# A change to a kernel

A Trainium2 kernel in raw Bass. Each change is traced through the code before it is run; then its result is given, and at the end why.

## The inputs

From the reference program:

~~~python
kernel_name = 'mk_sandwich_d1_jaxref_r8_5f4898'
~~~

The reference program's inputs, by name, type and shape:

~~~text
L0_attn_hidden_states: float32 [8, 256, 256]
L0_attn_in_proj_w: float32 [10304, 256]
L0_attn_conv_w: float32 [6144, 4]
L0_attn_conv_b: float32 [6144]
L0_attn_dt_bias: float32 [64]
L0_attn_A_log: float32 [64]
L0_attn_D: float32 [64]
L0_attn_norm_w: float32 [4096]
L0_attn_out_proj_w: float32 [256, 4096]
L0_ffn_gate_w: float32 [8, 256]
L0_ffn_expert_fc1: float32 [8, 176, 256]
L0_ffn_expert_fc2: float32 [8, 176, 256]
L0_ffn_expert_proj: float32 [8, 256, 176]
L0_ffn_shared_fc1: float32 [704, 256]
L0_ffn_shared_fc2: float32 [704, 256]
L0_ffn_shared_proj: float32 [256, 704]
L0_ffn_shared_gate_w: float32 [1, 256]
~~~

## The kernel

This version passes the check below. Parts that the changes do not touch are left out, as marked.

~~~python
import concourse.bass as bass
# ... lines 2 to 8 stand in the diff
    AX = mybir.AxisListType
    NBATCH, SEQ, HID = 8, 256, 256
    TOK = NBATCH * SEQ
    TILES = TOK // 128
    KH = HID // 128
    GROUPS, HPG, P = 8, 8, 64
    HEADS = GROUPS * HPG
    CT = HPG * P // 128
    CONVT = CT + 2
    TAPS = 4
    PAIRS = NBATCH // 2
# ... lines 20 to 26 stand in the diff
    CROWS = PARTS * ROUTES
    CHUNKS = TOK // UT
# ... lines 29 to 36 stand in the diff
            return outer.enter_context(nc.semaphore(name))
        def need(eng, s, value):
            if isinstance(value, int) and value <= 0:
                return
            eng.wait_ge(s, value)
        cs_parts = nc.dram_tensor("cs_parts", (GROUPS, LROWS, NBATCH * BLK * 128), bf16, kind="Internal").ap()
        def make_sb(stack):
            return lambda name, shape, dt: stack.enter_context(nc.sbuf_tensor(name, shape, dt))
        sb = make_sb(outer)
        PS = outer.enter_context(nc.psum_tensor("PS", [128, 8, 512], fp32))
        xnT_hi = sb("xnT_hi", [128, KH, TOK], f32r)
        xnT_lo = sb("xnT_lo", [128, KH, TOK], f32r)
        outT = sb("outT", [128, KH, TOK], fp32)
# ... lines 50 to 53 left out
        sb = make_sb(mamba)
        dt_sb = sb("dt_sb", [128, TILES, GROUPS, HPG], fp32)
        wraw = sb("wraw", [128, KH * CONVT * 128], fp32)
        praw = sb("praw", [128, NPAR], fp32)
        wx_hi = sb("wx_hi", [128, KH, CONVT * 128], f32r)
        wx_lo = sb("wx_lo", [128, KH, CONVT * 128], f32r)
        wz_hi = sb("wz_hi", [128, KH, CT * 128], f32r)
        wz_lo = sb("wz_lo", [128, KH, CT * 128], f32r)
# ... lines 62 to 70 stand in the diff
        s0 = ExitStack()
        sb = make_sb(s0)
# ... lines 73 to 78 left out
        alog = sb("alog", [128, HEADS], fp32)
# ... lines 80 to 82 left out
        std = sb("std", [128, TILES], fp32)
        rstd = sb("rstd", [128, TILES], fp32)
# ... lines 85 to 90 stand in the diff
        s_x0 = [sem(f"s0_x{i}") for i in range(4)]
        s_c0 = sem("s0_const_in")
# ... lines 93 to 109 left out
        s_ms = sem("s0_memset")
        QT = TILES // 4
        with nc.Block() as block:
            @block.sync
            def _(sp):
                for i in range(4):
# ... lines 116 to 122 stand in the diff
                sp.dma_start(wraw[:, :], wx_d[0, :, :]).then_inc(s_raw, 16)
                sp.wait_ge(s_p, PARTS)
                for i in range(PARTS):
                    for g in range(GROUPS):
                        sp.dma_start(cs_parts[g, HPG * i:HPG * i + HPG, :],
                                     csp[i][HPG * g:HPG * g + HPG, :]).then_inc(s_scr, 16)
                sp.wait_ge(s_scr, 16 * PARTS * GROUPS)
            @block.gpsimd
# ... lines 131 to 137 stand in the diff
            def _(dve):
                for i in range(4):
                    dve.wait_ge(s_x0[i], 16)
                    for t in range(QT * i, QT * i + QT):
                        ins = dve.bn_stats(st[:, t, :], x_v[:, t, :])
                    ins.then_inc(s_stat, 1)
                    dve.wait_ge(s_stat, 2 * i + 1)
                    for t in range(QT * i, QT * i + QT):
                        ins = dve.bn_aggr(mv[:, t, :], st[:, t, :])
                    ins.then_inc(s_stat, 1)
                for i in range(4):
# ... lines 149 to 151 left out
                    dve.wait_ge(s_rstd, i + 1)
                    for t in range(a, b):
# ... lines 154 to 162 stand in the diff
                for n in range(4 * KH):
                    i, k = n // KH, n % KH
                    dve.wait_ge(s_hi0, n + 1)
                    dve.tensor_tensor(xnT_lo[:, k, 512 * i:512 * i + 512], PS[:, n, :],
# ... lines 167 to 170 left out
                dve.tensor_tensor(v[:, :].rearrange("p (t h) -> p t h", h=HEADS),
                                  PS[:, 0:2, :].rearrange("p b (t h) -> p (b t) h", h=HEADS),
                                  dtb[:, :].unsqueeze(1).to_broadcast([128, TILES, HEADS]), ALU.add).then_inc(s_v, 1)
                dve.wait_ge(s_a, 2)
                dve.tensor_scalar(w[:, :], e[:, :], 1.0, None, ALU.add).then_inc(s_v, 1)
                dve.wait_ge(s_v, 2)
                dve.scalar_tensor_tensor(r[:, :], w[:, :], -1.0, e[:, :], ALU.add, ALU.subtract).then_inc(s_v, 1)
                dve.reciprocal(q[:, :], w[:, :]).then_inc(s_v, 1)
                dve.wait_ge(s_v, 4)
                dve.tensor_tensor(q[:, :], r[:, :], q[:, :], ALU.mult).then_inc(s_v, 1)
# ... lines 181 to 185 left out
                dve.scalar_tensor_tensor(dt_flat, v[:, :], 0.0, lnw[:, :], ALU.max, ALU.add).then_inc(s_v, 1)
                dve.wait_ge(s_v, 7)
                dve.wait_ge(s_a, 4)
                dve.scalar_tensor_tensor(r[:, :].rearrange("p (t h) -> p t h", h=HEADS),
                                         dt_flat.rearrange("p (t h) -> p t h", h=HEADS), -1.0,
                                         expA[:, :].unsqueeze(1).to_broadcast([128, TILES, HEADS]),
                                         ALU.mult, ALU.mult).then_inc(s_v, 1)
                psum = PS[0:HEADS, :, 0:BLK * 128]
                for i in range(PARTS - 1):
                    src = psum if i == 0 else csr[0][:, :].rearrange("p (b n) -> p b n", b=NBATCH)
# ... lines 196 to 199 left out
                    if i + 1 < PARTS - 1:
                        dve.wait_ge(s_r, i + 1)
            @block.scalar
            def _(act):
                act.wait_ge(s_ms, 1)
                for i in range(4):
# ... lines 206 to 212 stand in the diff
                    act.wait_ge(s_xt, n + 1)
                    act.activation(xnT_hi[:, k, 512 * i:512 * i + 512], PS[:, n, :], ACT.Copy).then_inc(s_hi0, 1)
# ... lines 215 to 218 left out
                act.activation(e[:, :], e[:, :], ACT.Exp, scale=-1.0).then_inc(s_a, 1)
                act.wait_ge(s_v, 2)
                act.activation(lnw[:, :], w[:, :], ACT.Ln).then_inc(s_a, 1)
                act.activation(expA[:, :], alog[:, :], ACT.Exp).then_inc(s_a, 1)
                act.wait_ge(s_cs, 1)
                act.activation(csp[0][:, :].rearrange("p (b n) -> p b n", b=NBATCH),
                               PS[0:HEADS, :, 0:BLK * 128], ACT.Copy).then_inc(s_p, 1)
                for i in range(1, PARTS):
                    act.wait_ge(s_r, i)
# ... lines 228 to 234 stand in the diff
                        for t in range(QT):
                            mm = pe.transpose(PS[:, KH * i + k, 128 * t:128 * t + 128],
                                              xn[:, QT * i + t, 128 * k:128 * k + 128], ident[:, :])
                        mm.then_inc(s_xt, 1)
                pe.wait_ge(s_wdt, 2)
                pe.wait_ge(s_lo0, 4 * KH)
                for t in range(TILES):
                    n = 0
                    for lhs, rhs in ((xnT_hi, wdt_hi), (xnT_hi, wdt_lo), (xnT_lo, wdt_hi)):
                        for k in range(KH):
                            mm = pe.matmul(PS[:, t // 8, HEADS * (t % 8):HEADS * (t % 8) + HEADS],
# ... lines 246 to 248 left out
                mm.then_inc(s_dtp, 1)
                pe.wait_ge(s_v, 8)
                dA = dtw[4]
                for b in range(NBATCH):
                    for blk, (c, m) in enumerate(((0, umask), (0, sufmask), (1, umask))):
                        t = 2 * b + c
                        mm = pe.matmul(PS[0:HEADS, b, 128 * blk:128 * blk + 128],
                                       dA[:, HEADS * t:HEADS * t + HEADS], m[:, :], start=True, stop=True)
                mm.then_inc(s_cs, 1)
        s0.close()
        sb = make_sb(mamba)
# ... lines 260 to 262 left out
        BC = sb("BC", [128, 2, 2, UT], fp32)
        acc = sb("acc", [128, 3, UT], fp32)
        xdt = sb("xdt", [128, 2, 2, HPG, P], fp32)
        M = sb("M", [128, 2, BLK, HPG, 128], fp32)
        cbm = sb("cbm", [128, BLK * 128], fp32)
        sz = sb("sz", [128, CT, UT], fp32)
# ... lines 269 to 271 left out
        g_hi = sb("g_hi", [128, CT, UT], f32r)
        g_lo = sb("g_lo", [128, CT, UT], f32r)
# ... lines 274 to 280 stand in the diff
        y_done, xdt_done, oacc_done = sem("y_done"), sem("xdt_done"), sem("proj_added")
        pa_done, pd_done = sem("conv_params_ready"), sem("skip_params_ready")
        ssq_link, gy_done, lo_done = sem("squares_added"), sem("gated_done"), sem("g_lo_done")
        wx_lo_done, wz_lo_done, wo_lo_done = sem("wx_lo_done"), sem("wz_lo_done"), sem("wo_lo_done")
# ... lines 285 to 290 stand in the diff
            body(0, False)
            with eng.Fori(1, GROUPS - 1) as g:
                body(g, False)
            body(GROUPS - 1, True)
        with nc.Block() as block:
            @block.sync
            def _(sp):
                def load_lr(g, q, b, bt):
# ... lines 299 to 309 stand in the diff
                sp.dma_start(wraw[:, 0:KH * CT * 128], wz_d[0, :, :]).then_inc(s_raw, 16)
                sp.wait_ge(wz_lo_done, CT)
                sp.dma_start(wraw[:, 0:CT * HID], wo_d[0, :, :]).then_inc(s_raw, 16)
                def body(g, last):
                    for q in range(PAIRS):
                        u = PAIRS * g + q
                        for b in range(2):
# ... lines 317 to 321 left out
                            if q == 1 and b == 0:
                                sp.wait_ge(wo_lo_done, CT * (g + 1))
                                sp.wait_ge(pd_done, g + 1)
                                sp.dma_start(praw[:, :], par_d[g + 1, :, :]).then_inc(s_par, 16)
                                sp.dma_start(wraw[:, :], wx_d[g + 1, :, :]).then_inc(s_raw, 16)
                            if q == 3 and b == 0:
                                sp.wait_ge(wx_lo_done, CONVT * (g + 2))
                                sp.dma_start(wraw[:, 0:KH * CT * 128], wz_d[g + 1, :, :]).then_inc(s_raw, 16)
                            if q == 3 and b == 1:
                                sp.wait_ge(wz_lo_done, CT * (g + 2))
                                sp.dma_start(wraw[:, 0:CT * HID], wo_d[g + 1, :, :]).then_inc(s_raw, 16)
                groups(sp, body)
            @block.tensor
            def _(pe):
                def in_proj(bank, whi, wlo, c0, q, s):
                    n = 0
                    for lhs, rhs in ((whi, xnT_hi), (whi, xnT_lo), (wlo, xnT_hi)):
                        for k in range(KH):
                            mm = pe.matmul(PS[:, bank, :], lhs[:, k, c0:c0 + 128], rhs[:, k, UT * q:UT * q + UT],
                                           start=(n == 0), stop=(n == 3 * KH - 1))
                            n += 1
                    mm.then_inc(s, 1)
# ... lines 344 to 378 stand in the diff
                    mm.then_inc(t_done, 1)
                def y_t(par, bt, half):
                    if half == 0:
                        pe.wait_ge(m_done, BLK * bt + BLK)
                        pe.wait_ge(xdt_done, 2 * bt + 2)
                    need(pe, y_done, 2 * bt + half)
                    for cc in range(2):
                        ct = 2 * half + cc
                        for c in range(2):
                            for s in range(2):
                                h = 2 * ct + s
                                lhs = xdt[:, par, c, h, :]
                                o = PS[P * s:P * s + P, 5, SEQ * cc + 128 * c:SEQ * cc + SEQ]
# ... lines 392 to 466 stand in the diff
                    n = CONVT * v + k
# ... lines 468 to 474 stand in the diff
                    act.wait_ge(conv_done, CONVT * v + k + 1)
                    if k < 2:
                        need(act, cb_done, 2 * v - 2)
                        dst = BC[:, vp, k, :]
                    else:
                        need(act, y_done, 4 * v - 5 + (k - 2) // 2)
                        dst = xT[:, vp, k - 2, :]
                    act.activation(dst, acc[:, k % 3, :], ACT.Silu).then_inc(xs_done, 1)
                def z_silu(u, ct):
# ... lines 484 to 495 stand in the diff
                    need(act, ssq_link, 2 * n - 2)
                    act.activation(y2[:, half, :, :], y[:, half, :, :], ACT.Square).then_inc(sq_done, 1)
# ... lines 498 to 504 stand in the diff
                    act.wait_ge(s_raw, 48 * g + 16)
                    need(act, a_done, CONVT * PAIRS * g - CONVT + k + 1)
                    act.activation(wx_hi[:, :, 128 * k:128 * k + 128], wraw_x[:, :, 128 * k:128 * k + 128],
                                   ACT.Copy).then_inc(wx_hi_done, 1)
                def split_z(g, ct):
                    act.wait_ge(s_raw, 48 * g + 32)
                    need(act, z_done, CT * PAIRS * g - CT + ct + 1)
                    act.activation(wz_hi[:, :, 128 * ct:128 * ct + 128], wraw_z[:, :, 128 * ct:128 * ct + 128],
                                   ACT.Copy).then_inc(wz_hi_done, 1)
# ... lines 514 to 520 stand in the diff
                    for ct in range(CT):
                        act.wait_ge(wo_scaled, CT * g + ct + 1)
                        act.activation(wo_hi[:, ct, :], wraw_o[:, ct, :], ACT.Copy).then_inc(wo_hi_done, 1)
                for k in range(CONVT):
                    split_x(0, k)
                for k in range(CONVT):
# ... lines 527 to 533 left out
                def body(g, last):
                    for q in range(PAIRS):
                        u = PAIRS * g + q
                        first = isinstance(u, int) and u == 0
# ... lines 538 to 593 stand in the diff
                groups(act, body)
                end = 2 * PAIRS * GROUPS
                for half in range(2):
                    square(end - 1, half)
                    gated_hi(PAIRS * GROUPS - 1, 1, end - 1, half)
            @block.vector
            def _(dve):
# ... lines 601 to 612 stand in the diff
                            dve.wait_ge(tap_link, 2 * n + i)
                        dve.scalar_tensor_tensor(dst[:, :, s:SEQ], src[:, :, 0:SEQ - s],
# ... lines 615 to 628 stand in the diff
                    dve.wait_ge(pd_done, g + 1)
                    need(dve, sq_done, n - 1)
                    need(dve, gy_done, n - 1)
                    for cc in range(2):
                        ct = 2 * half + cc
                        ins = dve.scalar_tensor_tensor(y[:, half, cc, :], xT[:, up, ct, SEQ * b:SEQ * b + SEQ],
                                                       par_d_sb[:, ct:ct + 1], PY[:, cc, :], ALU.mult, ALU.add)
                    ins.then_inc(y_done, 1)
                def scale_x(g, q, par, b, bt, c):
                    dve.wait_ge(t_done, 2 * bt + c + 1)
                    need(dve, yt_done, 2 * bt - 2)
                    t = 4 * q + 2 * b + c
# ... lines 641 to 652 stand in the diff
                    need(dve, conv_done, CONVT * PAIRS * g)
                    dve.tensor_copy(par_a[:, :], praw[:, 0:PA]).then_inc(pa_done, 1)
                def skip_params(g):
                    dve.wait_ge(s_par, 16 * g + 16)
                    need(dve, y_done, 4 * PAIRS * g)
# ... lines 658 to 661 left out
                def body(g, last):
                    for q in range(PAIRS):
                        u = PAIRS * g + q
                        first = isinstance(u, int) and u == 0
                        ahead = not (last and q == PAIRS - 1)
                        gv, v = (g + 1 if q == PAIRS - 1 else g), u + 1
                        up = q % 2
                        gy_, upy = (g if q else g - 1), 1 - up
                        bt = 2 * u
# ... lines 671 to 688 stand in the diff
                        bt = 2 * u + 1
# ... lines 690 to 715 stand in the diff
                    for half in range(2):
# ... lines 717 to 720 left out
                        pool.wait_ge(zs_done, CT * u + 2 * half + 2)
                        need(pool, hi_done, n - 1)
                        need(pool, lo_done, n - 1)
                        pool.tensor_tensor(gy[:, half, :, :], y[:, half, :, :], sz[:, cts, ts],
                                           ALU.mult).then_inc(gy_done, 1)
                        pool.wait_ge(sq_done, n + 1)
                        tok = ssq[:, UT * q + SEQ * b:UT * q + SEQ * b + SEQ]
                        for cc in range(2):
                            need(pool, ssq_link, 2 * n + cc)
                            pool.tensor_tensor(tok, tok, y2[:, half, cc, :], ALU.add).then_inc(ssq_link, 1)
# ... lines 731 to 733 left out
                def split_x(g, k):
                    pool.wait_ge(wx_hi_done, CONVT * g + k + 1)
# ... lines 736 to 772 left out
        sb = make_sb(outer)
# ... lines 774 to 776 left out
        f_hot = sb("f_hot", [CROWS, FT * 128], bf16)
# ... lines 778 to 784 left out
        sb = make_sb(s2)
        xo = sb("xo", [128, TILES, HID], fp32)
        ones = sb("ones", [128, 1], fp32)
# ... lines 788 to 792 left out
        tie = sb("tie", [128, E * E], fp32)
# ... lines 794 to 817 left out
        with nc.Block() as block:
# ... lines 819 to 831 left out
            def _(pe):
                pe.wait_ge(s_on, 1)
                for t in range(TILES):
                    mm = pe.matmul(PS[:, 7, t:t + 1], ssq[:, 128 * t:128 * t + 128], ones[:, :], start=True, stop=True)
# ... lines 836 to 993 left out
        sb = make_sb(s3)
# ... lines 995 to 1012 left out
        with nc.Block() as block:
# ... lines 1014 to 1033 left out
                def project(j, par, c):
                    pe.wait_ge(hlo_done, j + 1)
                    need(pe, fa_done, j)
                    for m in range(KH):
                        w0 = 512 + 128 * m
                        for n, (whl, hhl) in enumerate(((wf_hi, h_hi), (wf_hi, h_lo), (wf_lo, h_hi))):
                            mm = pe.matmul(PS[:, 6 + m, :], whl[:, par, w0:w0 + 128], hhl[:, c, :],
                                           start=(n == 0), stop=(n == 2))
                    mm.then_inc(p_done, 1)
# ... lines 1043 to 1083 left out
            def _(dve):
# ... lines 1085 to 1100 left out
                end = CHUNKS * FT
# ... lines 1102 to 1120 left out
        sb = make_sb(outer)
# ... lines 1122 to 1125 left out
        with nc.Block() as block:
            @block.tensor
            def _(pe):
                for t in range(TILES):
                    for k in range(KH):
                        mm = pe.transpose(PS[:, t // 2, HID * (t % 2) + 128 * k:HID * (t % 2) + 128 * k + 128],
# ... lines 1132 to 1135 left out
            def _(dve):
                for i in range(4):
                    a, b = QT * i, QT * i + QT
                    for t in range(a, b):
                        dve.wait_ge(s_tr4, t // 2 + 1)
                        ins = dve.bn_stats(st[:, t, :], tile_ps(t))
                    ins.then_inc(s_d4, 1)
                    dve.wait_ge(s_d4, 4 * i + 1)
                    for t in range(a, b):
                        ins = dve.bn_aggr(mv[:, t, :], st[:, t, :])
# ... lines 1146 to 1152 left out
                    dve.tensor_tensor(res[:, a:b, :], res[:, a:b, :], x1[:, a:b, :], ALU.add).then_inc(s_o4, 1)
# ... lines 1154 to 1164 left out
            def _(sp):
                for i in range(4):
                    a, b = QT * i, QT * i + QT
                    sp.wait_ge(s_o4, i + 1)
                    sp.dma_start(out_v[:, a:b, :], res[:, a:b, :]).then_inc(s_out, 16)
                sp.wait_ge(s_out, 16 * 4)
def kernel(L0_attn_hidden_states, L0_attn_in_proj_w, L0_attn_conv_w, L0_attn_conv_b, L0_attn_dt_bias,
# ... lines 1172 to 1178 left out
    G, CT, HID, INTER, GN, H = 8, 4, 256, 4096, 1024, 64
    E, F, FS, FT = 8, 176, 704, 17
# ... lines 1181 to 1194 left out
    par = np.concatenate([tiles(by_group(bcx(cw), 4), CT + 2), tiles(by_group(bcx(cb)), CT + 2),
# ... lines 1196 to 1201 left out
    wp = np.concatenate([a(L0_ffn_expert_proj).transpose(0, 2, 1).reshape(E * F, HID), a(L0_ffn_shared_proj).T, pad])
    wf = np.concatenate([w12, wp.reshape(FT, 128, HID)], axis=2)
    wg = np.concatenate([a(L0_ffn_gate_w), a(L0_ffn_shared_gate_w), np.zeros((1, HID), np.float32)])
    one = lambda v: np.asarray(v, np.float32)
    i, j = np.arange(128)[None, :], np.arange(128)[:, None]
    upper = one(j <= i)
# ... lines 1208 to 1220 stand in the diff
        v = np.ascontiguousarray(v)
        arrays[f"in_{name}"] = v
        aps.append(nc.dram_tensor(f"in_{name}", v.shape, mb.dt.from_np(v.dtype), kind="ExternalInput").ap())
    aps.append(nc.dram_tensor("out", x.shape, mb.dt.float32, kind="ExternalOutput").ap())
# ... lines 1225 to 1227 left out
~~~

## The check

Each version is built for the chip and then run in the instruction-level simulator with its race detector on. The run must end, and the outputs must be finite and agree with the reference within bounds. A version can fail by a data race, a semaphore race, a deadlock, NaN or inf, wrong values, a read of memory that it has not written, or a refusal by the build. The simulator fills memory that was never written with NaN and refuses most reads of bytes that still belong to an earlier tile.

## Change 1, to the kernel above

~~~diff
--- before.py
+++ after.py
@@ -2,7 +2,7 @@
 from concourse import mybir
 from contextlib import ExitStack
 def mamba_moe_sandwich_kernel(nc, x_d, wx_d, wz_d, wo_d, par_d, wdt_d, dtb_d, alog_d,
-                              wf_d, wg_d, sq_const_d, mask_d, tie_d, neg_hot_d, f_hot_d, out_d):
+                              wf_d, wg_d, sq_const_d, mask_d, tie_d, l_const_d, r_const_d, f_hot_d, out_d):
     fp32, f32r, bf16 = mybir.dt.float32, mybir.dt.float32r, mybir.dt.bfloat16
     ALU = mybir.AluOpType
     ACT = mybir.ActivationFunctionType
@@ -20,7 +20,8 @@
     UT = 2 * SEQ
     PARTS = 3
     LROWS = PARTS * HPG
-    DROWS = LROWS + PARTS
+    SUMS = LROWS + PARTS
+    DROWS = SUMS + 64
     INTER = HEADS * P
     E, ROUTES = 8, 9
     FT = 17
@@ -29,8 +30,10 @@
     EPS = 1e-5
     NPAR = CONVT * TAPS + CONVT + CT + CT
     PA = CONVT * TAPS + CONVT
-    ZBANK = (1, 0, 1, 0)
+    XBANK = (0, 1, 0, 7, 0, 1)
+    ZBANK = (7, 1, 7, 1)
     BLK = 3
+    BORDER = (0, 2, 1)
     outer = ExitStack()
     with outer:
         def sem(name):
@@ -62,9 +65,8 @@
         wo_hi = sb("wo_hi", [128, CT, HID], f32r)
         wo_lo = sb("wo_lo", [128, CT, HID], f32r)
         mask = sb("mask", [128, BLK * 128], fp32)
-        L = sb("L", [DROWS, 2, BLK * 128], bf16)
-        R = sb("R", [DROWS, 2, HPG, 256], bf16)
-        neg_hot = sb("neg_hot", [DROWS, HPG], fp32)
+        L = sb("L", [DROWS, 2, 2, BLK * 128], bf16)
+        R = sb("R", [DROWS, 2, 2, 2, HPG, 64], bf16)
         wraw_x = wraw[:, :].rearrange("p (k n) -> p k n", k=KH)
         wraw_z = wraw[:, 0:KH * CT * 128].rearrange("p (k n) -> p k n", k=KH)
         wraw_o = wraw[:, 0:CT * HID].rearrange("p (c n) -> p c n", c=CT)
@@ -85,6 +87,8 @@
         xn = sb("xn", [128, TILES, HID], fp32)
         dtw = [sb(f"dtw{i}", [128, TILES * HEADS], fp32) for i in range(6)]
         csr = [sb(f"csr{i}", [HEADS, NBATCH * BLK * 128], fp32) for i in range(2)]
+        l_const = sb("l_const", [DROWS, 2 * BLK * 128], fp32)
+        r_const = sb("r_const", [DROWS, HPG * 64], fp32)
         csp = [sb(f"csp{i}", [HEADS, NBATCH * BLK * 128], bf16) for i in range(PARTS)]
         x_v = outT[:, :, :].rearrange("p k t -> p (k t)").rearrange("p (t c) -> p t c", c=HID)
         xd_v = x_d.rearrange("(t p) c -> p t c", p=128)
@@ -116,7 +120,7 @@
                     sp.dma_start(x_v[:, QT * i:QT * i + QT, :], xd_v[:, QT * i:QT * i + QT, :]).then_inc(s_x0[i], 16)
                 for dst, src in ((ident, sq_const_d[:, 0:128]), (umask, sq_const_d[:, 128:256]),
                                  (sufmask, sq_const_d[:, 256:384]), (mask, mask_d), (dtb, dtb_d),
-                                 (alog, alog_d), (neg_hot, neg_hot_d)):
+                                 (alog, alog_d), (l_const, l_const_d), (r_const, r_const_d)):
                     sp.dma_start(dst[:, :], src).then_inc(s_c0, 16)
                 sp.dma_start(wdt_raw[:, :, :], wdt_d.rearrange("p (k n) -> p k n", k=KH)).then_inc(s_c0, 16)
                 sp.dma_start(praw[:, :], par_d[0, :, :]).then_inc(s_par, 16)
@@ -131,7 +135,12 @@
             def _(pool):
                 pool.memset(epsc[:, :], EPS).then_inc(s_ms, 1)
                 pool.memset(ssq[:, :], 0.0).then_inc(s_ms, 1)
-                pool.memset(L[:, :, :], 1.0).then_inc(s_ms, 1)
+                pool.wait_ge(s_c0, 16 * 9)
+                for b in range(2):
+                    pool.tensor_copy(L[:, b, :, :], l_const[:, :].rearrange("p (s n) -> p s n", s=2))
+                    for c in range(2):
+                        pool.tensor_copy(R[:, b, c, :, :, :].rearrange("p s h i -> p s (h i)"),
+                                         r_const[:, :].unsqueeze(1).to_broadcast([DROWS, 2, HPG * 64]))
                 pool.wait_ge(s_xn, 4)
                 pool.memset(outT[:, :, :], 0.0).then_inc(s_ms, 1)
             @block.vector
@@ -154,9 +163,6 @@
                         ins = dve.tensor_scalar(xn[:, t, :], x_v[:, t, :], mv[:, t, 0:1], rstd[:, t:t + 1],
                                                 ALU.subtract, ALU.mult)
                     ins.then_inc(s_xn, 1)
-                dve.wait_ge(s_c0, 16 * 8)
-                for i in range(2):
-                    dve.tensor_copy(R[:, i, :, :], neg_hot[:, :].unsqueeze(2).to_broadcast([DROWS, HPG, 256]))
                 dve.wait_ge(s_wdt, 1)
                 dve.tensor_tensor(wdt_lo[:, :, :], wdt_raw[:, :, :], wdt_hi[:, :, :].bitcast(fp32),
                                   ALU.subtract).then_inc(s_wdt, 1)
@@ -206,7 +212,7 @@
                     act.wait_ge(s_stat, 2 * i + 2)
                     act.activation(std[:, QT * i:QT * i + QT], mv[:, QT * i:QT * i + QT, 1], ACT.Sqrt,
                                    bias=epsc[:, 0:1]).then_inc(s_sqrt, 1)
-                act.wait_ge(s_c0, 16 * 8)
+                act.wait_ge(s_c0, 16 * 9)
                 act.activation(wdt_hi[:, :, :], wdt_raw[:, :, :], ACT.Copy).then_inc(s_wdt, 1)
                 for n in range(4 * KH):
                     i, k = n // KH, n % KH
@@ -228,7 +234,7 @@
                     act.activation(csp[i][:, :], csr[i - 1][:, :], ACT.Copy).then_inc(s_p, 1)
             @block.tensor
             def _(pe):
-                pe.wait_ge(s_c0, 16 * 8)
+                pe.wait_ge(s_c0, 16 * 9)
                 for i in range(4):
                     pe.wait_ge(s_xn, i + 1)
                     for k in range(KH):
@@ -274,7 +280,7 @@
         a_done, z_done, t_done, cb_done = sem("a_done"), sem("z_done"), sem("t_done"), sem("cb_done")
         d_done, yt_done, o_done = sem("decay_done"), sem("yT_done"), sem("proj_done")
         t0_done, xs_done, zs_done = sem("tap3_done"), sem("conv_silu_done"), sem("z_silu_done")
-        clamp_done, exp_done = sem("clamp_done"), sem("exp_done")
+        exp_done = sem("exp_done")
         sq_done, hi_done = sem("y_squared"), sem("g_hi_done")
         wx_hi_done, wz_hi_done, wo_hi_done, wo_scaled = sem("wx_hi_done"), sem("wz_hi_done"), sem("wo_hi_done"), sem("wo_scaled")
         cbm_done, conv_done, tap_link, m_done = sem("cb_masked"), sem("conv_done"), sem("tap_link"), sem("m_done")
@@ -285,6 +291,7 @@
         l_in = [sem(f"l_in{b}") for b in range(2)]
         r_in = [sem(f"r_in{b}") for b in range(2)]
         PT = PS[:, 4, :]
+        PO = PS[:, 6, :]
         PY = PS[:, 5, :].rearrange("p (c t) -> p c t", c=2)
         PD = PS[:, 2:4, :]
         def groups(eng, body):
@@ -299,11 +306,12 @@
                     need(sp, d_done, BLK * (bt - 2) + BLK)
                     n = 2 * q + b
                     src = cs_parts[g, :, BLK * 128 * n:BLK * 128 * n + BLK * 128]
-                    sp.dma_start(L[0:LROWS, b, :], src).then_inc(l_in[b], 16)
+                    sp.dma_start(L[0:LROWS, b, :, :], src.unsqueeze(1).to_broadcast([LROWS, 2, BLK * 128])).then_inc(l_in[b], 16)
                     rows = src.rearrange("(p h) t -> p h t", h=HPG)
                     for c in range(2):
-                        sp.dma_start(R[LROWS:DROWS, b, :, 128 * c:128 * c + 128],
-                                     rows[:, :, 256 * c:256 * c + 128]).then_inc(r_in[b], 16)
+                        for s in range(2):
+                            t = 256 * c + 64 * s
+                            sp.dma_start(R[LROWS:SUMS, b, c, s, :, :], rows[:, :, t:t + 64]).then_inc(r_in[b], 16)
                 load_lr(0, 0, 0, 0)
                 load_lr(0, 0, 1, 1)
                 sp.wait_ge(wx_lo_done, CONVT)
@@ -344,35 +352,36 @@
                 def conv_in(g, q, v, k, free):
                     need(pe, *free)
                     pe.wait_ge(wx_lo_done, CONVT * g + k + 1)
-                    in_proj(k % 2, wx_hi, wx_lo, 128 * k, q, a_done)
+                    in_proj(XBANK[k], wx_hi, wx_lo, 128 * k, q, a_done)
                 def z_in(g, q, u, ct, free):
                     need(pe, *free)
                     pe.wait_ge(wz_lo_done, CT * g + ct + 1)
                     in_proj(ZBANK[ct], wz_hi, wz_lo, 128 * ct, q, z_done)
                 def c_by_b(u, up, b, bt):
                     pe.wait_ge(xs_done, CONVT * u + 2)
-                    need(pe, xdt_done, 2 * bt)
+                    if b == 0:
+                        need(pe, oacc_done, KH * (u - 1))
+                    else:
+                        pe.wait_ge(cbm_done, bt)
                     t = SEQ * b
-                    pe.matmul(PT[:, 0:256], BC[:, up, 0, t:t + 128], BC[:, up, 1, t:t + 256],
+                    pe.matmul(PO[:, 0:256], BC[:, up, 0, t:t + 128], BC[:, up, 1, t:t + 256],
                               start=True, stop=True)
-                    pe.matmul(PT[:, 256:384], BC[:, up, 0, t + 128:t + 256], BC[:, up, 1, t + 128:t + 256],
+                    pe.matmul(PO[:, 256:384], BC[:, up, 0, t + 128:t + 256], BC[:, up, 1, t + 128:t + 256],
                               start=True, stop=True).then_inc(cb_done, 1)
-                def decay(u, b, bt, blk):
-                    if blk == 0:
+                def decay(u, b, bt, n):
+                    if n == 0:
                         pe.wait_ge(l_in[b], 16 * (u + 1))
-                        pe.wait_ge(r_in[b], 32 * (u + 1))
-                    need(pe, m_done, BLK * bt + blk)
-                    c = min(blk, 1)
-                    for hh in range(2):
-                        mm = pe.matmul(PS[:, 2 + hh, :], L[:, b, 128 * blk:128 * blk + 128],
-                                       R[:, b, 4 * hh:4 * hh + 4, 128 * c:128 * c + 128], start=True, stop=True)
+                        pe.wait_ge(r_in[b], 64 * (u + 1))
+                    need(pe, exp_done, BLK * bt + n)
+                    blk = BORDER[n]
+                    for s in range(2):
+                        mm = pe.matmul(PS[:, 2 + s, :], L[:, b, s, 128 * blk:128 * blk + 128],
+                                       R[:, b, min(blk, 1), s, :, :], start=True, stop=True)
                     mm.then_inc(d_done, 1)
                 def turn_x(u, up, b, bt, c):
                     if c == 0:
                         pe.wait_ge(xs_done, CONVT * u + CONVT)
-                        pe.wait_ge(cbm_done, bt + 1)
-                    else:
-                        pe.wait_ge(xdt_done, 2 * bt + 1)
+                    need(pe, xdt_done, 2 * bt + c)
                     t = SEQ * b + 128 * c
                     for ct in range(CT):
                         mm = pe.transpose(PT[:, 128 * ct:128 * ct + 128], xT[:, up, ct, t:t + 128], ident[:, :])
@@ -392,75 +401,76 @@
                                 rhs = M[:, par, 0:2, h, :] if c == 0 else M[:, par, 2, h, :]
                                 mm = pe.matmul(o, lhs, rhs, start=(c == 0), stop=(c == 1))
                     mm.then_inc(yt_done, 1)
-                def project(g, u, ct0):
-                    if ct0 == 0:
+                def project(g, u, m):
+                    if m == 0:
                         pe.wait_ge(lo_done, 4 * u + 4)
                         pe.wait_ge(wo_lo_done, CT * g + CT)
-                        need(pe, oacc_done, u)
-                    for ct in (ct0, ct0 + 1):
-                        for m in range(KH):
-                            for n, (lhs, rhs) in enumerate(((wo_hi, g_hi), (wo_hi, g_lo), (wo_lo, g_hi))):
-                                mm = pe.matmul(PS[:, 6 + m, :], lhs[:, ct, 128 * m:128 * m + 128], rhs[:, ct, :],
-                                               start=(ct == 0 and n == 0), stop=(ct == CT - 1 and n == 2))
-                    if ct0 == 2:
-                        mm.then_inc(o_done, 1)
+                        pe.wait_ge(cbm_done, min(2 * u + 4, 2 * PAIRS * GROUPS) if isinstance(u, int) else 2 * u + 4)
+                    else:
+                        pe.wait_ge(oacc_done, KH * u + m)
+                    for ct in range(CT):
+                        for n, (lhs, rhs) in enumerate(((wo_hi, g_hi), (wo_hi, g_lo), (wo_lo, g_hi))):
+                            mm = pe.matmul(PO, lhs[:, ct, 128 * m:128 * m + 128], rhs[:, ct, :],
+                                           start=(ct == 0 and n == 0), stop=(ct == CT - 1 and n == 2))
+                    mm.then_inc(o_done, 1)
                 def body(g, last):
                     for q in range(PAIRS):
                         u = PAIRS * g + q
                         first = isinstance(u, int) and u == 0
                         ahead = not (last and q == PAIRS - 1)
                         gv, qv, v = (g + 1 if q == PAIRS - 1 else g), (q + 1) % PAIRS, u + 1
+                        gu = g if q else g - 1
                         up = q % 2
                         bt = 2 * u
-                        done = lambda k, w: (conv_done, CONVT * w + k + 1)
-                        zdone = lambda ct: (zs_done, CT * u + ct + 1)
-                        if ahead:
-                            conv_in(gv, qv, v, 0, done(4, u))
+                        done = lambda w, k: (conv_done, CONVT * w + k + 1)
+                        zdone = lambda w, ct: (zs_done, CT * w + ct + 1)
                         c_by_b(u, up, 0, bt)
                         decay(u, 0, bt, 0)
+                        if ahead:
+                            conv_in(gv, qv, v, 0, done(u, 4))
+                        decay(u, 0, bt, 1)
                         if not first:
                             y_t(1, bt - 1, 0)
                         if ahead:
-                            conv_in(gv, qv, v, 1, done(5, u))
-                        decay(u, 0, bt, 1)
+                            conv_in(gv, qv, v, 1, done(u, 5) if first else zdone(u - 1, 3))
+                        decay(u, 0, bt, 2)
+                        turn_x(u, up, 0, bt, 0)
+                        z_in(g, q, u, 0, done(u, 3) if first else zdone(u - 1, 2))
                         if not first:
                             y_t(1, bt - 1, 1)
-                        turn_x(u, up, 0, bt, 0)
-                        decay(u, 0, bt, 2)
-                        if ahead:
-                            conv_in(gv, qv, v, 2, done(0, v))
+                        if ahead:
+                            conv_in(gv, qv, v, 2, done(v, 0))
                         turn_x(u, up, 0, bt, 1)
-                        z_in(g, q, u, 0, done(1, v) if ahead else done(5, u))
-                        z_in(g, q, u, 1, done(2, v) if ahead else done(4, u))
-                        z_in(g, q, u, 2, zdone(0))
-                        z_in(g, q, u, 3, zdone(1))
+                        z_in(g, q, u, 1, done(v, 1) if ahead else zdone(u - 1, 3))
                         bt = 2 * u + 1
-                        if ahead:
-                            conv_in(gv, qv, v, 3, zdone(2))
                         c_by_b(u, up, 1, bt)
                         decay(u, 1, bt, 0)
-                        if not first:
-                            project(g if q else g - 1, u - 1, 0)
-                        if ahead:
-                            conv_in(gv, qv, v, 4, zdone(3))
+                        if ahead:
+                            conv_in(gv, qv, v, 3, zdone(u, 0))
                         decay(u, 1, bt, 1)
                         if not first:
-                            project(g if q else g - 1, u - 1, 2)
+                            project(gu, u - 1, 0)
+                        if ahead:
+                            conv_in(gv, qv, v, 4, done(v, 2))
+                        decay(u, 1, bt, 2)
                         y_t(0, bt - 1, 0)
-                        decay(u, 1, bt, 2)
-                        if ahead:
-                            conv_in(gv, qv, v, 5, done(3, v))
+                        if not first:
+                            project(gu, u - 1, 1)
+                        if ahead:
+                            conv_in(gv, qv, v, 5, zdone(u, 1))
+                        turn_x(u, up, 1, bt, 0)
                         y_t(0, bt - 1, 1)
-                        turn_x(u, up, 1, bt, 0)
+                        z_in(g, q, u, 2, done(v, 3) if ahead else zdone(u, 0))
                         turn_x(u, up, 1, bt, 1)
+                        z_in(g, q, u, 3, done(v, 5) if ahead else zdone(u, 1))
                 for k in range(CONVT):
-                    conv_in(0, 0, 0, k, (conv_done, k - 1))
+                    conv_in(0, 0, 0, k, (conv_done, (0, 0, 1, 0, 3, 2)[k]))
                 groups(pe, body)
                 end = 2 * PAIRS * GROUPS
                 y_t(1, end - 1, 0)
                 y_t(1, end - 1, 1)
                 project(GROUPS - 1, PAIRS * GROUPS - 1, 0)
-                project(GROUPS - 1, PAIRS * GROUPS - 1, 2)
+                project(GROUPS - 1, PAIRS * GROUPS - 1, 1)
             @block.scalar
             def _(act):
                 def tap3(g, v, k):
@@ -468,7 +478,7 @@
                     act.wait_ge(a_done, n + 1)
                     act.wait_ge(pa_done, g + 1)
                     need(act, xs_done, n - 2)
-                    act.activation(acc[:, k % 3, :], PS[:, k % 2, :], ACT.Identity,
+                    act.activation(acc[:, k % 3, :], PS[:, XBANK[k], :], ACT.Identity,
                                    scale=par_a[:, TAPS * k + TAPS - 1:TAPS * k + TAPS],
                                    bias=par_a[:, TAPS * CONVT + k:TAPS * CONVT + k + 1]).then_inc(t0_done, 1)
                 def conv_silu(vp, v, k):
@@ -484,12 +494,11 @@
                     act.wait_ge(z_done, CT * u + ct + 1)
                     need(act, gy_done, 4 * u - 1 + ct // 2)
                     act.activation(sz[:, ct, :], PS[:, ZBANK[ct], :], ACT.Silu).then_inc(zs_done, 1)
-                def decay_exp(bt, blk):
-                    n = BLK * bt + blk
-                    act.wait_ge(d_done, n + 1)
-                    act.activation(PD, PD, ACT.Relu, scale=-1.0).then_inc(clamp_done, 1)
-                    act.wait_ge(clamp_done, n + 1)
-                    act.activation(PD, PD, ACT.Exp, scale=-1.0).then_inc(exp_done, 1)
+                def decay_exp(par, bt, n):
+                    act.wait_ge(d_done, BLK * bt + n + 1)
+                    need(act, yt_done, 2 * bt - 2)
+                    act.activation(M[:, par, BORDER[n], :, :].rearrange("p h (s i) -> p s h i", s=2),
+                                   PD.rearrange("p s (h i) -> p s h i", i=64), ACT.Exp).then_inc(exp_done, 1)
                 def square(bt, half):
                     n = 2 * bt + half
                     act.wait_ge(y_done, n + 1)
@@ -498,7 +507,7 @@
                 def gated_hi(u, b, bt, half):
                     n = 2 * bt + half
                     act.wait_ge(gy_done, n + 1)
-                    need(act, o_done, u)
+                    need(act, o_done, KH * u)
                     act.activation(g_hi[:, 2 * half:2 * half + 2, SEQ * b:SEQ * b + SEQ], gy[:, half, :, :],
                                    ACT.Copy).then_inc(hi_done, 1)
                 def split_x(g, k):
@@ -514,7 +523,7 @@
                 def split_o(g):
                     act.wait_ge(s_raw, 48 * g + 48)
                     act.wait_ge(s_par, 16 * g + 16)
-                    need(act, o_done, PAIRS * g)
+                    need(act, o_done, KH * PAIRS * g)
                     for ct in range(CT):
                         act.activation(wraw_o[:, ct, :], wraw_o[:, ct, :], ACT.Copy,
                                        scale=praw[:, PA + CT + ct:PA + CT + ct + 1]).then_inc(wo_scaled, 1)
@@ -538,56 +547,58 @@
                         ahead = not (last and q == PAIRS - 1)
                         gv, v, vp = (g + 1 if q == PAIRS - 1 else g), u + 1, (q + 1) % 2
                         bt = 2 * u
+                        decay_exp(0, bt, 0)
                         if ahead:
                             tap3(gv, v, 0)
-                        decay_exp(bt, 0)
+                        decay_exp(0, bt, 1)
                         if ahead:
                             tap3(gv, v, 1)
-                        decay_exp(bt, 1)
                         if not first:
                             square(bt - 1, 0)
-                        decay_exp(bt, 2)
+                        decay_exp(0, bt, 2)
                         if not first:
                             gated_hi(u - 1, 1, bt - 1, 0)
+                        z_silu(u, 0)
+                        if not first:
                             square(bt - 1, 1)
                         if ahead:
                             tap3(gv, v, 2)
+                            conv_silu(vp, v, 0)
+                            conv_silu(vp, v, 1)
+                        z_silu(u, 1)
                         if not first:
                             gated_hi(u - 1, 1, bt - 1, 1)
-                        if ahead:
-                            conv_silu(vp, v, 0)
-                            conv_silu(vp, v, 1)
-                        z_silu(u, 0)
-                        z_silu(u, 1)
-                        if ahead:
-                            conv_silu(vp, v, 2)
-                        z_silu(u, 2)
-                        z_silu(u, 3)
                         if q == 1:
                             split_o(g)
                         if q == 3 and not last:
                             for k in range(3, CONVT):
                                 split_x(g + 1, k)
                         bt = 2 * u + 1
+                        decay_exp(1, bt, 0)
                         if ahead:
                             tap3(gv, v, 3)
-                        decay_exp(bt, 0)
+                        decay_exp(1, bt, 1)
                         if ahead:
                             tap3(gv, v, 4)
-                        decay_exp(bt, 1)
+                        decay_exp(1, bt, 2)
                         if q == 2 and not last:
                             for k in range(3):
                                 split_x(g + 1, k)
-                        decay_exp(bt, 2)
+                        if ahead:
+                            conv_silu(vp, v, 2)
                         square(bt - 1, 0)
                         if ahead:
                             tap3(gv, v, 5)
+                            conv_silu(vp, v, 3)
                         gated_hi(u, 0, bt - 1, 0)
+                        if ahead:
+                            conv_silu(vp, v, 4)
+                        z_silu(u, 2)
                         square(bt - 1, 1)
+                        if ahead:
+                            conv_silu(vp, v, 5)
                         gated_hi(u, 0, bt - 1, 1)
-                        if ahead:
-                            for k in range(3, CONVT):
-                                conv_silu(vp, v, k)
+                        z_silu(u, 3)
                         if q == 3 and not last:
                             for ct in range(CT):
                                 split_z(g + 1, ct)
@@ -601,12 +612,12 @@
                 def mask_cb(bt):
                     dve.wait_ge(cb_done, bt + 1)
                     need(dve, m_done, BLK * bt)
-                    dve.tensor_tensor(cbm[:, :], PT[:, 0:BLK * 128], mask[:, :], ALU.mult).then_inc(cbm_done, 1)
+                    dve.tensor_tensor(cbm[:, :], PO[:, 0:BLK * 128], mask[:, :], ALU.mult).then_inc(cbm_done, 1)
                 def conv(g, v, k):
                     n = CONVT * v + k
                     dve.wait_ge(t0_done, n + 1)
                     dve.wait_ge(pa_done, g + 1)
-                    src = PS[:, k % 2, :].rearrange("p (b t) -> p b t", b=2)
+                    src = PS[:, XBANK[k], :].rearrange("p (b t) -> p b t", b=2)
                     dst = acc[:, k % 3, :].rearrange("p (b t) -> p b t", b=2)
                     for i, s in enumerate(range(1, TAPS)):
                         if i:
@@ -615,14 +626,14 @@
                                                  par_a[:, TAPS * k + TAPS - 1 - s:TAPS * k + TAPS - s],
                                                  dst[:, :, s:SEQ], ALU.mult, ALU.add)\
                            .then_inc(conv_done if s == TAPS - 1 else tap_link, 1)
-                def decay_cb(par, bt, blk):
-                    if blk == 0:
+                def decay_cb(par, bt, n):
+                    if n == 0:
                         dve.wait_ge(cbm_done, bt + 1)
-                    dve.wait_ge(exp_done, BLK * bt + blk + 1)
-                    need(dve, yt_done, 2 * bt - 2)
-                    dve.tensor_tensor(M[:, par, blk, :, :], PD.rearrange("p b (h i) -> p (b h) i", i=128),
-                                      cbm[:, 128 * blk:128 * blk + 128].unsqueeze(1).to_broadcast([128, HPG, 128]),
-                                      ALU.mult).then_inc(m_done, 1)
+                    dve.wait_ge(exp_done, BLK * bt + n + 1)
+                    blk = BORDER[n]
+                    dve.scalar_tensor_tensor(M[:, par, blk, :, :], M[:, par, blk, :, :], 1.0,
+                                             cbm[:, 128 * blk:128 * blk + 128].unsqueeze(1).to_broadcast([128, HPG, 128]),
+                                             ALU.min, ALU.mult).then_inc(m_done, 1)
                 def add_skip(g, up, b, bt, half):
                     n = 2 * bt + half
                     dve.wait_ge(yt_done, n + 1)
@@ -641,12 +652,10 @@
                     dve.tensor_tensor(xdt[:, par, c, :, :], PT.rearrange("p (h e) -> p h e", h=HPG),
                                       dt_sb[:, t, g, :].unsqueeze(2).to_broadcast([128, HPG, P]),
                                       ALU.mult).then_inc(xdt_done, 1)
-                def add_proj(q, u):
-                    dve.wait_ge(o_done, u + 1)
-                    for m in range(KH):
-                        o = outT[:, m, UT * q:UT * q + UT]
-                        ins = dve.tensor_tensor(o, PS[:, 6 + m, :], o, ALU.add)
-                    ins.then_inc(oacc_done, 1)
+                def add_proj(q, u, m):
+                    dve.wait_ge(o_done, KH * u + m + 1)
+                    o = outT[:, m, UT * q:UT * q + UT]
+                    dve.tensor_tensor(o, PO, o, ALU.add).then_inc(oacc_done, 1)
                 def conv_params(g):
                     dve.wait_ge(s_par, 16 * g + 16)
                     need(dve, t0_done, CONVT * PAIRS * g)
@@ -671,18 +680,18 @@
                         if q == PAIRS - 1 and ahead:
                             conv_params(g + 1)
                         mask_cb(bt)
+                        decay_cb(0, bt, 0)
                         if ahead:
                             conv(gv, v, 0)
-                        decay_cb(0, bt, 0)
                         if not first:
                             add_skip(gy_, upy, 1, bt - 1, 0)
+                        decay_cb(0, bt, 1)
                         if ahead:
                             conv(gv, v, 1)
-                        decay_cb(0, bt, 1)
+                        decay_cb(0, bt, 2)
+                        scale_x(g, q, 0, 0, bt, 0)
                         if not first:
                             add_skip(gy_, upy, 1, bt - 1, 1)
-                        scale_x(g, q, 0, 0, bt, 0)
-                        decay_cb(0, bt, 2)
                         if ahead:
                             conv(gv, v, 2)
                         scale_x(g, q, 0, 0, bt, 1)
@@ -690,26 +699,29 @@
                         if q == 0:
                             skip_params(g)
                         mask_cb(bt)
+                        decay_cb(1, bt, 0)
                         if ahead:
                             conv(gv, v, 3)
-                        decay_cb(1, bt, 0)
+                        decay_cb(1, bt, 1)
+                        if not first:
+                            add_proj((q - 1) % PAIRS, u - 1, 0)
                         if ahead:
                             conv(gv, v, 4)
-                        decay_cb(1, bt, 1)
+                        decay_cb(1, bt, 2)
                         add_skip(g, up, 0, bt - 1, 0)
                         if not first:
-                            add_proj((q - 1) % PAIRS, u - 1)
-                        decay_cb(1, bt, 2)
+                            add_proj((q - 1) % PAIRS, u - 1, 1)
                         if ahead:
                             conv(gv, v, 5)
+                        scale_x(g, q, 1, 1, bt, 0)
                         add_skip(g, up, 0, bt - 1, 1)
-                        scale_x(g, q, 1, 1, bt, 0)
                         scale_x(g, q, 1, 1, bt, 1)
                 groups(dve, body)
                 end = 2 * PAIRS * GROUPS
                 add_skip(GROUPS - 1, 1, 1, end - 1, 0)
                 add_skip(GROUPS - 1, 1, 1, end - 1, 1)
-                add_proj(PAIRS - 1, PAIRS * GROUPS - 1)
+                for m in range(KH):
+                    add_proj(PAIRS - 1, PAIRS * GROUPS - 1, m)
             @block.gpsimd
             def _(pool):
                 def gate(u, q, b, bt):
@@ -1208,13 +1220,18 @@
     squares = np.concatenate([one(i == j), upper, -one(j > i)], axis=1)
     mask = np.concatenate([upper, np.ones((128, 128), np.float32), upper], axis=1)
     tie = np.tile(one(np.arange(E)[None, :] < np.arange(E)[:, None]).reshape(1, -1), (128, 1))
-    neg_hot = np.concatenate([np.tile(-np.eye(8, dtype=np.float32), (3, 1)), np.zeros((3, 8), np.float32)])
+    after = one(np.arange(128)[None, None, :] > 64 * np.arange(2)[None, :, None] + np.arange(64)[:, None, None])
+    after = np.stack([after, 0 * after, after], axis=2)
+    l_const = np.concatenate([np.zeros((24, 768), np.float32), np.ones((3, 768), np.float32), after.reshape(64, -1)])
+    r_const = np.concatenate([np.repeat(np.tile(-np.eye(8, dtype=np.float32), (3, 1)), 64, axis=1),
+                              np.zeros((3, 512), np.float32),
+                              np.tile(np.eye(64, dtype=np.float32) * np.float32(-2.0 ** 120), (1, 8))])
     route = np.concatenate([np.repeat(np.arange(E), F), np.full(FT * 128 - E * F, E)])
     f_hot = np.tile(one(np.arange(E + 1)[:, None] == route[None, :]), (3, 1))
     ins = dict(x=x, wx=k_major(by_group(bcx(np.concatenate([wx, wB, wC])), HID)), wz=k_major(wz.reshape(G, -1, HID)),
                wo=wo, par=par, wdt=k_major(wdt[None])[0], dtb=np.tile(a(L0_attn_dt_bias), (128, 1)),
                alog=np.tile(a(L0_attn_A_log), (128, 1)), wf=wf, wg=k_major(wg[None])[0], squares=squares, mask=mask,
-               tie=tie, neg_hot=neg_hot, f_hot=f_hot)
+               tie=tie, l_const=l_const, r_const=r_const, f_hot=f_hot)
     nc = bacc.Bacc("TRN2", target_bir_lowering=False, num_devices=1)
     arrays, aps = {}, []
     for name, v in ins.items():
~~~

### Trace

1. Hunks in order.
- Signature: `neg_hot_d` becomes `l_const_d`, `r_const_d`.
- Constants: `SUMS`=27, `DROWS`=91, `XBANK`=(0,1,0,7,0,1), `ZBANK`=(7,1,7,1), `BORDER`=(0,2,1).
- `L`, `R` reshaped; `neg_hot` removed; staging tiles `l_const`, `r_const`.
- Setup: nine constant DMAs on `s_c0`; Pool fills `L`/`R`; the DVE fill goes.
- `clamp_done` removed; `PO` = bank 6.
- `load_lr`: `L` twice, four `R` DMAs on `r_in`.
- PE: C·B moves to bank 6, decay in halves of 64 columns, projection one `m` at a time, new order.
- ACT: `decay_exp` writes `M` in SBUF, new order of silus, squares and gated copies.
- DVE: `mask_cb` from `PO`, `decay_cb` in place on `M`, `add_proj` per `m`, new order.
- Host: `l_const`, `r_const` arrays.

2. Is the `s_c0` count right? The loop has ident, umask, sufmask, mask, dtb, alog, l_const, r_const: 8, plus `wdt_raw`: 9. All printed waits say `16 * 9`. Closed. `s_ms` now reaches 3; the printed wait is `act.wait_ge(s_ms, 1)`, and other waits on it, if any, are in omitted lines.

3. Do the constants land where they are read? `after` is [64,2,128], stacked on axis 2 to [64,2,3,128], reshaped to 768 columns ordered (s, blk, t), which matches `L[:, b, s, 128*blk:...]`. Rows are 24+3+64=91. `r_const` columns are (h,i), 512 wide, matching `R[..., s, h, i]`. The 64 extra rows add -2^120 exactly where j > 64s+i, so Exp gives 0 there, and blk 1 has zeros. Everywhere else `ALU.min` with 1.0 replaces the clamp. Every row of `L` and `R` is written by Pool in the setup block. No fault.

4. Is `r_in` counted right? Four DMAs of 16 per load give 64; PE waits `64 * (u + 1)`. The source slice t = 256c+64s gives 0, 64, 256, 320, inside 384. `L`/`R` reuse still waits on `d_done`, three per bt. Closed.

5. Bank 0: k=0,2,4, waiting conv_done of (u,4), (v,0), (v,2). Bank 1 in PE order: conv 1, z1, conv 5, z3, waiting zs(u-1,3), conv(v,1), zs(u,1), conv(v,5). Bank 7: z0, conv 3, z2, waiting zs(u-1,2), zs(u,0), conv(v,3). Each wait names the previous reader of that bank. The prologue tuple (0,0,1,0,3,2) does the same. Closed.

6. Bank 6. `c_by_b` with b=1 waits `cbm_done` >= 2u+1, so mask 2u has read it. `project` with u-1, m=0 waits cbm_done >= 2(u-1)+4 = 2u+2; m=1 waits oacc_done >= 2(u-1)+1. The next b=0 waits oacc_done >= KH*(u-1).
At u=1 that last value is 0 and `need` returns. Can PE then overwrite C·B of bt=1 before mask_cb(1) reads it? In u=0, `z_in(g, q, u, 2, done(v, 3))` waits conv_done >= 10; DVE issues conv(1,3) after `decay_cb(1, 1, 0)`, which itself waits `cbm_done` >= 2. So the read is ordered. Closed.

7. `PD` and `M`. PE overwrites `PD` after `exp_done` >= BLK*bt+n, and ACT is now its only reader. ACT writes `M[par]` after yt_done >= 2bt-2, both halves of y_t(bt-2). DVE's in-place op waits `exp_done`, then increments `m_done`, for which `y_t` waits. Closed.

8. `o_done` now counts two per u: `gated_hi` waits KH*u, `split_o` KH*PAIRS*g, `add_proj` KH*u+m+1. These agree.

9. Now the in-order streams at u=0, starting with ACT's gate work. First half: E0, tap 0, E, tap 1, E, `z_silu(u, 0)`, tap 2, two conv silus, `z_silu(u, 1)`. zs_done is 2. Before the change all four `z_silu` calls stood in this half.

10. Second half of ACT, tail, as the diff leaves it: `conv_silu(vp, v, 2)`, `square(bt - 1, 0)`, tap 5, conv silu 3, `gated_hi(u, 0, bt - 1, 0)`, conv silu 4, `z_silu(u, 2)`, `square(bt - 1, 1)`, conv silu 5, `gated_hi(u, 0, bt - 1, 1)`, and only then `z_silu(u, 3)`.

11. What feeds `gated_hi(0, 0, 0, 1)`? With n = 2*0+1 = 1 it executes `act.wait_ge(gy_done, n + 1)`, that is gy_done >= 2. The printed increment of `gy_done` is Pool's, in `gate`, one per half, so 2 needs half=1 of the first gate.

12. What does that half wait for? `pool.wait_ge(zs_done, CT * u + 2 * half + 2)` = 4*0 + 2 + 2 = 4. zs_done rises once per `z_silu`. After z_silu 0, 1, 2 it is 3. The fourth increment is `z_silu(0, 3)`, behind `gated_hi(0, 0, 0, 1)` in ACT's stream. For half 0 the same test gives 2, already met, so `gated_hi` for half 0 passes.

13. Can ACT go past the blocked instruction? The Trainium skill (TensorE and PSUM pages) says the ScalarE queue is strict FIFO; only TensorE reorders, and only weight loads. Pool is likewise stopped at its own wait. Could another gate supply gy_done = 2? Pool's gates run in turn, and the next comes after this half. Could the half-0 gate count twice? It has one `then_inc(gy_done, 1)`. The cycle ACT → gy_done → Pool → zs_done → ACT is closed.

14. Is the cycle certain for every u? In general ACT wants gy_done >= 4u+2, Pool wants zs_done >= 4u+4, and ACT has supplied 4u+3. It does not depend on timing, on `ahead` or on `first`. The other half-1 copy, `gated_hi(u - 1, 1, bt - 1, 1)`, comes after `z_silu(u-1, 3)` in the stream, so it alone would be fine.

15. Does something stop the run sooner? Up to this point PE steps z0, z1 and conv 0 to 5 have their free conditions met by DVE and ACT work ahead of the stall. PE would then starve too: conv 1 at u=1 needs zs(0,3). Nothing earlier in the printed lines fails.

16. Weighing: layout, bank hand-over and counts of the new scheme hold in the printed lines. The one fault is certain on every schedule and lies in the first pair: ACT waits for a gate that needs the silu queued behind that wait. The forecast is a hang.

Verdict before the run: it deadlocks (chance of passing: 3 in 100).

### Result

The version deadlocked.

~~~text
DeadlockException: Deadlock detected!
simulate(): machine quiescent with 13 timeline(s) still parked — deadlock:
  Core 0: ACT waits for PL, PL waits for ACT.
  The program has branches, so an instruction said to be still to come may never run.
  Core 0: ACT is stuck at I-3673 (Activation, kernel.py:511): gated_done (Sem150) is 1 and must be >= 2. PL I-7040 (TensorTensor, kernel.py:736) would add 1, but PL is stuck at it; 46 more instructions would add to it.
  Core 0: PL is stuck at I-7040 (TensorTensor, kernel.py:736): z_silu_done (Sem132) is 3 and must be >= 4. ACT I-3675 (Activation, kernel.py:496) would add 1, but comes 1 instruction after I-3673, where ACT is stuck; 44 more instructions would add to it.
  Core 0: SP is stuck at I-466 (DMACopy, kernel.py:309): decay_done (Sem127) is 7 and must be >= 9. PE I-1029 (Matmult, kernel.py:378) would add 1, but comes 1 in
~~~

## Trying a fix

Steps 10 to 13 already found it: ACT at I-3673, `gated_hi(0, 0, 0, 1)`, needs `gated_done` 2; Pool at I-7040 needs `z_silu_done` 4, has 3. The missing increment, I-3675, is `z_silu(u, 3)`. It must precede that gated copy; loosening Pool's wait would leave `sz` unwritten.

~~~diff
--- before.py
+++ after.py
@@ -598,6 +598,6 @@
                         if ahead:
                             conv_silu(vp, v, 5)
+                        z_silu(u, 3)
                         gated_hi(u, 0, bt - 1, 1)
-                        z_silu(u, 3)
                         if q == 3 and not last:
                             for ct in range(CT):
~~~

`z_silu(u, 3)` now waits for PE's fourth z projection, which needs `conv_done` for k=5 and `xdt_done` from the first `scale_x`; neither needs the gated copy behind it. Its own `gy_done` wait is 4u, supplied by the previous unit. Pool then gets 4u+4. No count changes. The risk is a race or a wrong value hidden by the hang, or an order in Pool's left-out stream; the printed hand-overs agree. Chance of passing: 87 in 100.

The patched version passed the check.

The run confirms the swap: the patched version ends, with no race reported and outputs within bounds; it was not run on a chip. The patch cures the fault and keeps the new schedule. It adds no real order, since the half-1 copy needs Pool's gate, which needs the fourth silu anyway. It gives up nothing that the change set out to do. The printed lines show no second place with this slip.

## Why change 1 failed

An in-order engine must not wait for another engine's increment that itself needs an instruction queued behind the wait. The rule comes from the code's waits and from the Trainium skill: the ScalarE queue is strict FIFO, and unsatisfiable semaphore waits hang a kernel. Before the change all four silus stood in the first half, ahead of both copies. A chip would hang too (not run).

The trace in hindsight. The forecast of a hang was right, and steps 10 to 12 decided it.

Step 15 is false on where PE starves: "PE would then starve too: conv 1 at u=1 needs zs(0,3)". PE reaches `decay(u, 0, bt, 1)` of u = 1 first, which waits `exp_done` >= 3*2 + 1 = 7 after six exps. The message's `decay_done` of 7 agrees, as passing that wait would give 8.

Step 13's "Pool's gates run in turn" rested partly on left-out lines; the message settles it, with Pool stuck at that very add. The failing run does not test the closings of steps 3 to 8 to the end, but the patched version keeps those lines and passes.

To carry over. When work is reordered on one in-order engine, check for each moved wait, and for each wait that now stands ahead of a moved instruction, whether the other engine's increment itself needs, directly or through further engines, something this engine issues later: here the copy of a gated half against the silu that the gate reads.
